# A change to a kernel

A Trainium2 kernel in raw Bass. Each change is traced through the code before it is run; then its result is given, and at the end why.

## The inputs

From the reference program:

~~~python
kernel_name = 'mk_prb_d1_jaxref_r8_c1e1c4'
~~~

The reference program's inputs, by name, type and shape:

~~~text
L0_attn_x: float32 [4, 512, 128]
L0_attn_Wq: float32 [128, 128]
L0_attn_Wk: float32 [128, 128]
L0_attn_Wv: float32 [128, 128]
L0_attn_Wo: float32 [128, 128]
L0_attn_W_down_kv: float32 [128, 32]
L0_attn_W_up_k: float32 [32, 128]
L0_attn_W_up_v: float32 [32, 128]
L0_ffn_Wr: float32 [8, 128]
L0_ffn_br: float32 [8]
L0_ffn_W1: float32 [8, 512, 128]
L0_ffn_b1: float32 [8, 512]
L0_ffn_W2: float32 [8, 128, 512]
L0_ffn_b2: float32 [8, 128]
L0_ffn_ln_w: float32 [128]
L0_ffn_ln_b: float32 [128]
~~~

## The kernel

This version passes the check below. Parts that the changes do not touch are left out, as marked.

~~~python
import concourse.bass as bass
from concourse import mybir
from contextlib import ExitStack
fp32 = mybir.dt.float32
bf16 = mybir.dt.bfloat16
i32 = mybir.dt.int32
ALU = mybir.AluOpType
ACT = mybir.ActivationFunctionType
AX = mybir.AxisListType
P = 128
B, S, D = 4, 512, 128
HEADS, HD = 16, 8
LATENT = 32
EXPERTS, F = 8, 512
QT = S // P
TILES = B * QT
PAIRS = B * HEADS
FC = F // P
CLAMP = 10000.0
SCALE = 1.0 / (float(D) ** 0.5 + 1e-8)
SLOTS = 2
SAFE = 64.0
GROUP = 4
GROUPS = PAIRS // GROUP
UNITS = 2 * PAIRS
QUADS = UNITS // GROUP
SCORE_SLOTS = 3
OUT_BANK, TURN_BANK = 6, 7
TURN_AFTER = 4 * GROUP + 1
HALVES = ((0, 3), (1, 2))
PARTS = 3
PRODUCTS = [(0, 0), (0, 1), (1, 0), (0, 2), (2, 0), (1, 1)]
ROW_STEP = 12
TOP = 2
WORK = (TOP * TILES * P + EXPERTS * (P - 1)) // P
Y_PAIRS = (WORK + 1) // 2
PANEL = 2 * F + D + FC
VW = HD + 1
VL = D + EXPERTS
VL_TILES = 3
VL_BANKS = -(-TILES // VL_TILES)
X_SLOTS = 8
HOT = 8
UNIT = 2 * S
NORM_ROWS = 32
CHAIN = dict(identity=(0, D), wk=(D, 2 * D), wv=(2 * D, 3 * D), w_down=(3 * D, 3 * D + LATENT))
CHAIN_WIDE = 3 * D + LATENT
REST = {}
REST_WIDE = 0
for _name, _wide in (("wq", D), ("wo", D), ("b_router", EXPERTS), ("ln_w", D), ("ln_b", D), ("below", P),
                     ("counting", P), ("place", 1), ("earlier", EXPERTS * EXPERTS), ("tile_of", TOP * TILES),
                     ("head_ones", NORM_ROWS), ("ranking", EXPERTS)):
    REST[_name] = (REST_WIDE, REST_WIDE + _wide)
    REST_WIDE += _wide
def build(nc, x_tiles, chain, w_up, w_router, rest, weights, decay, fold, mend, out):
    with ExitStack() as ctx:
        def sb(name, shape, dt=fp32):
            return ctx.enter_context(nc.sbuf_tensor(name, shape, dt))
        def sem(name):
            return ctx.enter_context(nc.semaphore(name))
        x_sb = sb("x_sb", [P, TILES, D])
        xn = x_sb
        xnT = sb("xnT", [D, TILES * P])
        chain_sb = sb("chain_sb", [P, CHAIN_WIDE])
        ident, wkT, wvT, wdown = (chain_sb[:, a:z] for a, z in CHAIN.values())
        rest_sb = sb("rest_sb", [P, REST_WIDE])
        wq_cols, wo_sb, b_router, ln_w, ln_b, below, counting, place, earlier, tile_of, head_ones, ranking = (
            rest_sb[:, a:z] for a, z in REST.values())
        wup_sb = sb("wup_sb", [LATENT, 2 * D])
        wlatT_sb = sb("wlatT_sb", [LATENT, D])
        wk_rec = sb("wk_rec", [D, D])
        wvl = sb("wvl", [D, VL])
        y_rows = sb("y_rows", [P, 2, 2, D])
        shared = sb("shared", [P, 8192])
        probs_fast = shared[:].rearrange("p (q g n) -> p q g n", q=2, g=GROUP)
        x_rows = shared[:, 0:X_SLOTS * D].rearrange("p (a d) -> p a d", d=D)
        norm_test = shared[:, UNIT:UNIT + S]
        hidden = shared[:, 2 * UNIT:3 * UNIT].rearrange("p (a c s) -> p a c s", a=2, c=FC)
        x_cols = shared[:, 3 * UNIT:3 * UNIT + 2 * P].rearrange("p (a s) -> p a s", a=2)
        panel = shared[:, 8 * UNIT - 4 * PANEL:8 * UNIT].rearrange("p (a w) -> p a w", a=4)
        panels = sb("panels", [P, EXPERTS, PANEL])
        flat = panels[:].rearrange("p e w -> p (e w)")
        gathered = flat[:, 0:TOP * TILES * D].rearrange("p (c t d) -> p c t d", c=TOP, d=D)
        z = flat[:, TOP * TILES * D:(TOP + 1) * TILES * D].rearrange("p (t d) -> p t d", d=D)
        x_again = xnT[:].rearrange("p (t d) -> p t d", t=TILES)
        stats = sb("stats", [P, TILES, 6])
        mv = sb("mv", [P, TILES, 2])
        std = sb("std", [P, TILES])
        rstd = sb("rstd", [P, TILES])
        shift = sb("shift", [P, TILES])
        newton = sb("newton", [P, 3, TILES])
        logits = sb("logits", [P, TILES, EXPERTS])
        chosen = sb("chosen", [P, TOP, TILES, EXPERTS])
        first, second = chosen[:, 0], chosen[:, 1]
        pick = sb("pick", [P, TILES, EXPERTS])
        top = sb("top", [P, 8, TILES])
        minus_half = top[:, 3, 0:QT]
        all_ones, below_b = sb("all_ones", [P, P], bf16), sb("below_b", [P, P], bf16)
        sel = sb("sel", [P, TILES, EXPERTS], bf16)
        count_i = sb("count_i", [P, EXPERTS], i32)
        ends = sb("ends", [P, 3, EXPERTS])
        over = sb("over", [P, EXPERTS, EXPERTS])
        out_heads = sb("out_heads", [P, S])
        running = out_heads[:, 0:P].rearrange("p (t e) -> p t e", t=TILES)
        placed = out_heads[:, 2 * P:4 * P].rearrange("p (a t e) -> p a t e", a=TOP, t=TILES)
        owner_f = sb("owner_f", [1, WORK, EXPERTS])
        slot_f = sb("slot_f", [P, TOP * TILES])
        slot_i = sb("slot_i", [P, TOP * TILES], i32)
        y_row = sb("y_row", [P, TOP * TILES], i32)
        parts_i = sb("parts_i", [P, 2, TOP * TILES], i32)
        parts_b = sb("parts_b", [P, 2, TOP * TILES], bf16)
        counting_b = sb("counting_b", [P, P], bf16)
        tile_of_b = sb("tile_of_b", [P, TOP * TILES], bf16)
        source_t = sb("source_t", [P, WORK])
        source_i = sb("source_i", [P, WORK], i32)
        owner_sum = sb("owner_sum", [1, WORK])
        owner = sb("owner", [1, WORK], i32)
        qT_sb = sb("qT_sb", [D, TILES * P])
        kT_sb = sb("kT_sb", [D, TILES * P])
        v_sb = sb("v_sb", [P, TILES, HEADS, VW])
        attn = qT_sb[:].rearrange("p (t h d) -> p t h d", t=TILES, h=HEADS)
        fold_sb = sb("fold_sb", [P, 2, S])
        mend_sb = sb("mend_sb", [P, S])
        ones_b = sb("ones_b", [P, NORM_ROWS], bf16)
        norm_max = sb("norm_max", [P, 2])
        norm_ok = sb("norm_ok", [P, 2])
        k_norm_max = sb("k_norm_max", [P, 2])
        bound = sb("bound", [NORM_ROWS, 4])
        verdict = sb("verdict", [P, 2])
        verdict_row = sb("verdict_row", [1, 4])
        flag = sb("flag", [1, 1], i32)
        folded = sb("folded", [P, S])
        parts = sb("parts", [P, 2, PARTS, S], bf16)
        inv_fast = sb("inv_fast", [P, QT, GROUP, 1])
        stacked = sb("stacked", [P, 2, 2, HEADS, S], bf16)
        q_rows, k_rows = stacked[:, 0], stacked[:, 1]
        stacked_words = stacked[:].rearrange("p a b h s -> p a b (h s)").bitcast(fp32)
        places = panel.rearrange("p a w -> p (a w)").bitcast(bf16)
        lane_hot = places[:, 0:TOP * TILES * P].rearrange("p (n l) -> p n l", l=P)
        tile_hot = places[:, TOP * TILES * P:TOP * TILES * (P + 3 * WORK)].rearrange("p (n a j) -> p n a j", a=3, j=WORK)
        squares = xnT[:].bitcast(bf16).rearrange("p (n s) -> p n s", s=S)
        words = stacked[:].rearrange("p a b h s -> p (a b h s)").bitcast(fp32)
        spot = [0]
        def take(n, size, part=P):
            a = words[0:part, spot[0]:spot[0] + n * size].rearrange("p (n s) -> p n s", n=n)
            spot[0] += n * size
            return a
        decay_sb = take(QT, S)
        q_head, k_head = take(SLOTS, S, HD), take(SLOTS, S, HD)
        clipped, decayed, probs, probsT = (take(SLOTS, S) for _ in range(4))
        row_max = sb("row_max", [P, SLOTS])
        neg_max = sb("neg_max", [P, SLOTS])
        row_sum = sb("row_sum", [P, SLOTS])
        inv_sum = sb("inv_sum", [P, SLOTS])
        acc = xn
        attnT = kT_sb[:].rearrange("p (t f) -> p t f", t=TILES)
        ps = ctx.enter_context(nc.psum_tensor("ps", [P, 8, 512], fp32))
        q_scr = nc.dram_tensor("q_scr", (PAIRS, HD, S), fp32, kind="Internal").ap()
        k_scr = nc.dram_tensor("k_scr", (PAIRS, HD, S), fp32, kind="Internal").ap()
        xn_scr = nc.dram_tensor("xn_scr", (P * TILES, D), fp32, kind="Internal").ap()
        y_scr = nc.dram_tensor("y_scr", (P * WORK, D), fp32, kind="Internal").ap()
        y_tiles = y_scr.rearrange("(p j) d -> p j d", j=WORK)
        x_in = [sem(f"x_in{b}") for b in range(B)]
        chain_in, rest_in, fold_in, weights_in, decay_in = (
            sem(n) for n in ("chain_in", "rest_in", "fold_in", "weights_in", "decay_in"))
        scratch_out, stored, xn_out, x_back = (sem(n) for n in ("scratch_out", "stored", "xn_out", "x_back"))
        head_in = [sem(f"head_in{u}") for u in range(SLOTS)]
        dve, gen_step = sem("dve_step"), sem("gen_step")
        var_ready, std_ready, rstd_ready, xn_ready, xn_scaled = (
            sem(n) for n in ("var_ready", "std_ready", "rstd_ready", "xn_ready", "xn_scaled"))
        prep_psum, prep_copied, xnT_psum, xnT_ready = (
            sem(n) for n in ("prep_psum", "prep_copied", "xnT_psum", "xnT_ready"))
        qk_psum, vl_psum, qk_ready, v_ready, logits_ready = (
            sem(n) for n in ("qk_psum", "vl_psum", "qk_ready", "v_ready", "logits_ready"))
        ones_set, below_cast, casts_ready, v_ones, rows_clear = (
            sem(n) for n in ("ones_set", "below_cast", "casts_ready", "v_ones", "rows_clear"))
        gap_ready, gap_exp, weights_ready = sem("gap_ready"), sem("gap_exp"), sem("weights_ready")
        sel_ready, prefix_psum, rows_ready, tiles_hot, lanes_hot, source_psum, source_ready = (
            sem(n) for n in ("sel_ready", "prefix_psum", "rows_ready", "tiles_hot", "lanes_hot", "source_psum", "source_ready"))
        scores_ready, scores_read, max_ready, probs_ready = (
            sem(n) for n in ("scores_ready", "scores_read", "max_ready", "probs_ready"))
        probsT_psum, probsT_ready, attn_psum, attn_read = (
            sem(n) for n in ("probsT_psum", "probsT_ready", "attn_psum", "attn_read"))
        x_tile_in = [sem(f"x_tile_in{u}") for u in range(X_SLOTS)]
        y_out = [sem(f"y_out{u}") for u in range(2)]
        y_back = [sem(f"y_back{b}") for b in range(B)]
        xT_psum, xT_read, panel_ready, hT_psum, hidden_ready, y_psum, y_read = (
            sem(n) for n in ("xT_psum", "xT_read", "panel_ready", "hT_psum", "hidden_ready", "y_psum", "y_read"))
        combine_step, acc_ready = sem("combine_step"), sem("acc_ready")
        squares_ready, norms_psum, norms_read, checks_ready, checks_psum, flag_ready = (
            sem(n) for n in ("squares_ready", "norms_psum", "norms_read", "checks_ready", "checks_psum", "flag_ready"))
        parts_ready = [sem("q_parts_ready"), sem("k_parts_ready")]
        rows_in = [sem(f"rows_in{u}") for u in range(2)]
        pool_step = sem("pool_step")
        fast_scores, fast_fixed, fast_probs, fast_used, fast_heads, fast_outT, fast_done, fast_step, out_clear = (
            sem(n) for n in ("fast_scores", "fast_fixed", "fast_probs", "fast_used", "fast_heads",
                             "fast_outT", "fast_done", "fast_step", "out_clear"))
        attnT_psum, attnT_ready, wo_psum, z_var, z_root, z_scaled, xb_step, rest_step, rest_ready, out_ready = (
            sem(n) for n in ("attnT_psum", "attnT_ready", "wo_psum", "z_var", "z_root", "z_scaled",
                             "xb_step", "rest_step", "rest_ready", "out_ready"))
        STATS_AT = (40, 62, 84, 93)
        SCALE_AT = (65, 87, 96, 103)
        PROJECT_GROUPS = (9, 11, 13)
        PROJECT_AT = [TURN_AFTER + 2 * GROUP * group + 4 for group in PROJECT_GROUPS] + [UNITS + 3 * GROUP + 1]
        MULTIPLY_AT = [n + 2 for n in PROJECT_AT]
        def batch_at(n, units, step=0):
            return units.index(n - step) if n - step in units else None
        def head_rows(ap, b):
            return ap[:, b * S:(b + 1) * S]
        def vl_place(t):
            return t // VL_TILES, t % VL_TILES * VL
        NORMS_AT, VERDICT_AT, CHECK_AT, FLAG_AT = 3, 5, 6, 8
        Y_BANKS = (6, 7)
        block = ctx.enter_context(nc.Block())
        @block.gpsimd
        def _(pool):
            for side in range(2):
                nc.gpsimd.memset(stacked_words[:, side, 0, :], 0.0).then_inc(rows_clear, 1)
            nc.gpsimd.memset(all_ones[:], 1.0).then_inc(ones_set, 1)
            nc.gpsimd.memset(v_sb[:, :, :, HD:VW], 1.0).then_inc(v_ones, 1)
            nc.gpsimd.memset(minus_half, -0.5).then_inc(xb_step, 1)
            pool.wait_ge(rest_in, 16)
            nc.gpsimd.tensor_copy(below_b[:], below).then_inc(below_cast, 1)
            nc.gpsimd.tensor_copy(ones_b[:], head_ones).then_inc(casts_ready, 1)
            nc.gpsimd.tensor_copy(counting_b[:], counting).then_inc(casts_ready, 1)
            nc.gpsimd.tensor_copy(tile_of_b[:], tile_of).then_inc(casts_ready, 1)
            def split(b):
                pool.wait_ge(fold_in, 2 * 16)
                for side, kept in enumerate((qT_sb, kT_sb)):
                    pool.wait_ge(qk_ready, 2 * b + side + 1)
                    if b:
                        pool.wait_ge(rows_in[(b - 1) % 2], len(PRODUCTS) * 2 * 16 * ((b - 1) // 2 + 1))
                    steps, whole = 2 * (2 * b + side), PARTS * b
                    nc.gpsimd.tensor_tensor(folded[:], kept[:, b * S:(b + 1) * S], fold_sb[:, side, :], ALU.mult).then_inc(pool_step, 1)
                    pool.wait_ge(pool_step, steps + 1)
                    nc.gpsimd.tensor_copy(parts[:, side, 0, :], folded[:]).then_inc(parts_ready[side], 1)
                    pool.wait_ge(parts_ready[side], whole + 1)
                    nc.gpsimd.tensor_tensor(folded[:], folded[:], parts[:, side, 0, :], ALU.subtract).then_inc(pool_step, 1)
                    pool.wait_ge(pool_step, steps + 2)
                    nc.gpsimd.tensor_copy(parts[:, side, 1, :], folded[:]).then_inc(parts_ready[side], 1)
                    pool.wait_ge(parts_ready[side], whole + 2)
                    nc.gpsimd.tensor_tensor(parts[:, side, 2, :], folded[:], parts[:, side, 1, :], ALU.subtract).then_inc(parts_ready[side], 1)
                    pool.wait_ge(parts_ready[side], whole + 3)
            split(0)
            pool.wait_ge(source_ready, 1)
            pool.wait_ge(xn_out, 16)
            for i in range(WORK):
                if i >= X_SLOTS:
                    pool.wait_ge(xT_psum, i - X_SLOTS + 1)
                nc.gpsimd.indirect_dma_start(x_rows[:, i % X_SLOTS, :], None, xn_scr,
                                             bass.IndirectOffsetOnAxis(ap=source_i[:, i:i + 1], axis=0)).then_inc(x_tile_in[i % X_SLOTS], 16)
            batch_tiles = lambda b: slice(b * QT, (b + 1) * QT)
            wide = lambda row: row.unsqueeze(1).to_broadcast([P, QT, D])
            pool.wait_ge(flag_ready, 1)
            fast = pool.value_load(flag[0:1, 0:1], min_val=0, max_val=1)
            with pool.If(fast == 1):
                split(1)
            pool.wait_ge(x_back, 16)
            for b in range(B):
                nc.gpsimd.tensor_tensor(x_again[:, batch_tiles(b), :], x_again[:, batch_tiles(b), :], wide(ln_b), ALU.add).then_inc(xb_step, 1)
            for u in range(2):
                pool.wait_ge(y_out[u], 16 * (Y_PAIRS // 2))
            pool.wait_ge(y_read, WORK)
            pool.wait_ge(rows_ready, 1)
            pool.wait_ge(weights_ready, 1)
            def gather(b):
                for t in range(b * QT, (b + 1) * QT):
                    for c in range(TOP):
                        n = c * TILES + t
                        nc.gpsimd.indirect_dma_start(gathered[:, c, t, :], None, y_scr,
                                                     bass.IndirectOffsetOnAxis(ap=y_row[:, n:n + 1], axis=0)).then_inc(y_back[b], 16)
            def combine(b):
                pool.wait_ge(y_back[b], TOP * QT * 16)
                tiles = batch_tiles(b)
                for c in range(TOP):
                    nc.gpsimd.tensor_tensor(gathered[:, c, tiles, :], gathered[:, c, tiles, :],
                                            top[:, 6 + c, tiles].unsqueeze(2).to_broadcast([P, QT, D]), ALU.mult).then_inc(combine_step, 1)
                pool.wait_ge(combine_step, b * (TOP + 1) + TOP)
                nc.gpsimd.tensor_tensor(gathered[:, 0, tiles, :], gathered[:, 0, tiles, :], gathered[:, 1, tiles, :],
                                        ALU.add).then_inc(combine_step, 1)
                pool.wait_ge(combine_step, b * (TOP + 1) + TOP + 1)
                nc.gpsimd.tensor_tensor(acc[:, tiles, :], acc[:, tiles, :], gathered[:, 0, tiles, :], ALU.add).then_inc(acc_ready, 1)
            def take_root(b):
                tiles = batch_tiles(b)
                pool.wait_ge(z_var, b + 1)
                nc.gpsimd.tensor_tensor(rstd[:, tiles], newton[:, 0, tiles], minus_half, ALU.pow).then_inc(z_root, 1)
            def finish_rest(b):
                tiles = batch_tiles(b)
                pool.wait_ge(z_scaled, 2 * (b + 1))
                nc.gpsimd.tensor_tensor(z[:, tiles, :], z[:, tiles, :], wide(ln_w), ALU.mult).then_inc(rest_step, 1)
                pool.wait_ge(rest_step, b + 1)
                nc.gpsimd.tensor_tensor(z[:, tiles, :], z[:, tiles, :], x_again[:, tiles, :], ALU.add).then_inc(rest_ready, 1)
            gather(0)
            gather(1)
            combine(0)
            with pool.If(fast == 1):
                split(2)
            gather(2)
            combine(1)
            pool.wait_ge(xb_step, B + 1)
            take_root(0)
            with pool.If(fast == 1):
                split(3)
            gather(3)
            finish_rest(0)
            combine(2)
            take_root(1)
            combine(3)
            finish_rest(1)
            take_root(2)
            take_root(3)
            finish_rest(2)
            finish_rest(3)
        @block.sync
        def _(sp):
            for b in range(B):
                sp.dma_start(x_sb[:, b * QT:(b + 1) * QT, :], x_tiles[:, b * QT:(b + 1) * QT, :]).then_inc(x_in[b], 16)
            sp.dma_start(rest_sb[:], rest).then_inc(rest_in, 16)
            sp.dma_start(fold_sb[:], fold).then_inc(fold_in, 16)
            sp.dma_start(mend_sb[:], mend).then_inc(fold_in, 16)
            sp.dma_start(panels[:], weights).then_inc(weights_in, 16)
            sp.wait_ge(xn_ready, TILES // 2)
            sp.wait_ge(xn_scaled, TILES // 2)
            sp.dma_start(xn_scr.rearrange("(p t) d -> p t d", t=TILES), xn[:]).then_inc(xn_out, 16)
            def stack_rows(b):
                for side in range(2):
                    for part in range(PARTS):
                        sp.wait_ge(parts_ready[side], b * PARTS + part + 1)
                        for n, product in enumerate(PRODUCTS):
                            if product[side] == part:
                                sp.dma_start(stacked[n:n + (HD - 1) * ROW_STEP + 1:ROW_STEP, side, b % 2, :, :],
                                             parts[:, side, part, :]).then_inc(rows_in[b % 2], 16)
            sp.wait_ge(rows_clear, 4)
            stack_rows(0)
            sp.wait_ge(qk_psum, B)
            sp.wait_ge(vl_psum, 1)
            sp.wait_ge(norms_psum, 2)
            sp.dma_start(x_again, x_tiles).then_inc(x_back, 16)
            for pair in range(Y_PAIRS):
                count = min(2, WORK - 2 * pair)
                sp.wait_ge(y_read, 2 * pair + count)
                sp.dma_start(y_tiles[:, 2 * pair:2 * pair + count, :], y_rows[:, pair % 2, 0:count, :]).then_inc(y_out[pair % 2], 16)
            sp.wait_ge(flag_ready, 1)
            fast = sp.value_load(flag[0:1, 0:1], min_val=0, max_val=1)
            sp.wait_ge(rows_in[0], len(PRODUCTS) * 2 * 16)
            with sp.If(fast == 1):
                for b in range(1, B):
                    if b >= 2:
                        sp.wait_ge(fast_scores, 2 * (b - 1) * UNITS // B)
                    stack_rows(b)
            with sp.Else():
                sp.wait_ge(qk_ready, 2 * B)
                sp.dma_start(decay_sb, decay.rearrange("(t p) k -> p t k", p=P)).then_inc(decay_in, 16)
                for sc, src in ((q_scr, qT_sb), (k_scr, kT_sb)):
                    for b in range(B):
                        sp.dma_start(sc[b * HEADS:(b + 1) * HEADS].rearrange("h d s -> d h s"),
                                     head_rows(src, b)).then_inc(scratch_out, 16)
                sp.wait_ge(scratch_out, 2 * B * 16)
                def load_head(pair, u):
                    sp.dma_start(q_head[:, u:u + 1, :], q_scr[bass.ds(pair, 1)].rearrange("a d s -> d a s")).then_inc(head_in[u], 16)
                    sp.dma_start(k_head[:, u:u + 1, :], k_scr[bass.ds(pair, 1)].rearrange("a d s -> d a s")).then_inc(head_in[u], 16)
                for u in range(SLOTS):
                    load_head(u, u)
                with sp.Fori(0, PAIRS // SLOTS - 1) as m:
                    n = m * SLOTS
                    for u in range(SLOTS):
                        sp.wait_ge(scores_ready, (n + (u + 1)) * QT)
                        load_head(n + (SLOTS + u), u)
            for b in range(B):
                sp.wait_ge(out_ready, b + 1)
                sp.dma_start(out[:, b * QT:(b + 1) * QT, :], z[:, b * QT:(b + 1) * QT, :]).then_inc(stored, 16)
            sp.wait_ge(stored, B * 16)
        @block.tensor
        def _(pe):
            pe.wait_ge(chain_in, 3 * 16)
            nc.tensor.matmul(ps[0:LATENT, 0, 0:D], wdown, wkT, start=True, stop=False)
            nc.tensor.matmul(ps[0:LATENT, 0, 0:D], wdown, wvT, start=False, stop=True).then_inc(prep_psum, 1)
            pe.wait_ge(prep_copied, 1)
            nc.tensor.matmul(ps[:, 1, 0:2 * D], wlatT_sb[:], wup_sb[:], start=True, stop=True).then_inc(prep_psum, 1)
            def turn_tokens(b):
                pe.wait_ge(xn_ready, (b + 1) * QT // 2)
                pe.wait_ge(xn_scaled, (b + 1) * QT // 2)
                if b >= 2:
                    pe.wait_ge(xnT_ready, b - 1)
                for t in range(QT):
                    last = nc.tensor.transpose(ps[:, 6 + b % 2, t * P:(t + 1) * P], xn[:, b * QT + t, :], ident)
                last.then_inc(xnT_psum, 1)
            def values(b):
                pe.wait_ge(xnT_ready, b + 1)
                for t in range(b * QT, (b + 1) * QT):
                    bank, at = vl_place(t)
                    last = nc.tensor.matmul(ps[:, bank, at:at + VL], xnT[:, t * P:(t + 1) * P], wvl[:], start=True, stop=True)
                if b == B - 1:
                    last.then_inc(vl_psum, 1)
            turn_tokens(0)
            turn_tokens(1)
            pe.wait_ge(prep_copied, 2)
            values(0)
            turn_tokens(2)
            values(1)
            turn_tokens(3)
            values(2)
            values(3)
            def project(b):
                tok = slice(b * S, (b + 1) * S)
                if b:
                    pe.wait_ge(qk_ready, 2 * b)
                nc.tensor.matmul(ps[:, 6, :], wq_cols, xnT[:, tok], start=True, stop=True)
                nc.tensor.matmul(ps[:, 7, :], wk_rec[:], xnT[:, tok], start=True, stop=True).then_inc(qk_psum, 1)
            def norms(round):
                pe.wait_ge(casts_ready, 1)
                pe.wait_ge(squares_ready, 4 * (round + 1))
                pe.wait_ge(v_ready, 3 + round)
                for n in range(4):
                    last = nc.tensor.matmul(ps[NORM_ROWS * n:NORM_ROWS * (n + 1), 2 + round, :], ones_b[:], squares[:, 4 * round + n, :],
                                            start=True, stop=True)
                last.then_inc(norms_psum, 1)
            pe.wait_ge(rest_in, 16)
            project(0)
            pe.wait_ge(ones_set, 1)
            pe.wait_ge(below_cast, 1)
            pe.wait_ge(v_ready, 1)
            pe.wait_ge(sel_ready, 1)
            tiles = ps[:, 0, 0:(TILES + 1) * EXPERTS].rearrange("p (t e) -> p t e", e=EXPERTS)
            nc.tensor.matmul(tiles[:, 0, :], below_b[:], sel[:, 0, :], start=True, stop=True, skip_group_check=True)
            for t in range(TILES):
                last = nc.tensor.matmul(tiles[:, t + 1:, :], all_ones[:], sel[:, t:t + 1, :].to_broadcast([P, TILES - t, EXPERTS]),
                                        start=(t == 0), stop=(t == TILES - 1), skip_group_check=True)
                if t == 0:
                    nc.tensor.matmul(tiles[:, 1:TILES, :], below_b[:], sel[:, 1:, :], start=False, stop=False, skip_group_check=True)
            last.then_inc(prefix_psum, 1)
            project(1)
            project(2)
            pe.wait_ge(v_ready, 2)
            pe.wait_ge(tiles_hot, 2)
            for n in range(TOP * TILES):
                if n % HOT == 0:
                    pe.wait_ge(lanes_hot, n // HOT + 1)
                last = nc.tensor.matmul(ps[:, 1, 0:2 * WORK], lane_hot[:, n, :], tile_hot[:, n, 1:3, :].rearrange("p a j -> p (a j)"),
                                        start=(n == 0), stop=(n == TOP * TILES - 1))
            last.then_inc(source_psum, 1)
            project(3)
            norms(0)
            def turn_places(i):
                pe.wait_ge(x_tile_in[i % X_SLOTS], 16 * (i // X_SLOTS + 1))
                if i < 2:
                    pe.wait_ge(v_ready, 5 + i)
                else:
                    pe.wait_ge(xT_read, i - 1)
                nc.tensor.transpose(ps[:, 4 + i % 2, 0:P], x_rows[:, i % X_SLOTS, :], ident).then_inc(xT_psum, 1)
            def widen(i):
                s = i % 2
                pe.wait_ge(xT_read, i + 1)
                pe.wait_ge(panel_ready, i + 1)
                if i < 2:
                    pe.wait_ge(source_ready, 1)
                else:
                    pe.wait_ge(hidden_ready, i - 1)
                for c in range(FC):
                    last = nc.tensor.matmul(ps[:, s, c * P:(c + 1) * P], panel[:, i % 4, c * P:(c + 1) * P], x_cols[:, s, :],
                                            start=True, stop=True)
                last.then_inc(hT_psum, 1)
            def narrow(i):
                pe.wait_ge(hidden_ready, i + 1)
                if i < 2:
                    pe.wait_ge(qk_ready, 2 * B)
                else:
                    pe.wait_ge(y_read, i - 1)
                for c in range(FC):
                    last = nc.tensor.matmul(ps[:, Y_BANKS[i % 2], 0:D], hidden[:, i % 2, c, :], panel[:, i % 4, F + c * D:F + (c + 1) * D],
                                            start=(c == 0), stop=(c == FC - 1))
                last.then_inc(y_psum, 1)
            for n in range(WORK + 2):
# ... lines 474 to 485 left out
            def turn_attention(b):
                for t in range(QT):
                    last = nc.tensor.transpose(ps[:, TURN_BANK, t * P:(t + 1) * P],
                                               attn[:, b * QT + t, :, :].rearrange("p h d -> p (h d)"), ident)
                last.then_inc(attnT_psum, 1)
            def project_attention(b):
                pe.wait_ge(attnT_ready, b + 1)
                for t in range(QT):
                    last = nc.tensor.matmul(ps[:, TURN_BANK, t * D:(t + 1) * D], attnT[:, b * QT + t, :], wo_sb,
                                            start=True, stop=True)
                last.then_inc(wo_psum, 1)
# ... lines 497 to 499 left out
                def scores(n):
                    group, half, g = n // (2 * GROUP), n // GROUP % 2, n % GROUP
                    b, h = divmod(group * GROUP + g, HEADS)
                    if n % (UNITS // B) == 0:
                        pe.wait_ge(rows_in[b % 2], (b // 2 + 1) * len(PRODUCTS) * 2 * 16)
                    if n >= SCORE_SLOTS:
                        pe.wait_ge(fast_probs, n - SCORE_SLOTS + 1)
                    for k in range(2):
                        keys = HALVES[half][k] * P
                        nc.tensor.matmul(ps[:, 2 * (n % SCORE_SLOTS) + k, :], k_rows[:, b % 2, h, keys:keys + P],
                                         q_rows[:, b % 2, h, :], start=True, stop=True).then_inc(fast_scores, 1)
# ... lines 511 to 532 left out
                def turn(group):
                    pe.wait_ge(fast_heads, group + 1)
                    if group:
                        pe.wait_ge(fast_done, group)
                    if group - 1 in PROJECT_GROUPS:
                        pe.wait_ge(out_ready, PROJECT_GROUPS.index(group - 1) + 1)
                    for t in range(QT):
                        last = nc.tensor.transpose(ps[:, TURN_BANK, t * P:(t + 1) * P], out_heads[:, t * P:(t + 1) * P], ident)
                    last.then_inc(fast_outT, 1)
# ... lines 542 to 556 left out
            with pe.Else():
                pe.wait_ge(y_read, WORK)
                def pair_scores(pair, u, t):
                    s = t % SLOTS
                    nc.tensor.matmul(ps[:, s, :], q_head[:, u, t * P:(t + 1) * P], k_head[:, u, :],
                                     start=True, stop=True).then_inc(scores_ready, 1)
                def transposes(s):
                    for k in range(QT):
                        last = nc.tensor.transpose(ps[:, 2 + s, k * P:(k + 1) * P], probs[:, s, k * P:(k + 1) * P], ident[:])
                    last.then_inc(probsT_psum, 1)
                def pair_outputs(b, h, s):
                    for k in range(QT):
                        last = nc.tensor.matmul(ps[:, 4 + s, 0:HD], probsT[:, s, k * P:(k + 1) * P],
                                                v_sb[:, bass.ds(b * QT + k, 1), bass.ds(h, 1), 0:HD], start=(k == 0), stop=(k == QT - 1))
                    last.then_inc(attn_psum, 1)
                with pe.Fori(0, B) as b, pe.Fori(0, HEADS // SLOTS) as m:
# ... lines 573 to 601 left out
            def scale_tokens(b):
                for t in range(b * QT + 2, b * QT + QT):
                    nc.scalar.activation(xn[:, t, :], x_sb[:, t, :], ACT.Identity, scale=rstd[:, t:t + 1],
                                         bias=shift[:, t:t + 1]).then_inc(xn_scaled, 1)
# ... lines 606 to 612 left out
            def keep_values(bank):
                first, count = bank * VL_TILES, min(VL_TILES, TILES - bank * VL_TILES)
                nc.scalar.copy(v_sb[:, first:first + count, :, 0:HD],
                               ps[:, bank, 0:count * VL].rearrange("p (k w) -> p k w", w=VL)[:, :, 0:D].rearrange(
                                   "p k (h d) -> p k h d", h=HEADS)).then_inc(v_ready, 1)
            def keep_rows(b):
                act.wait_ge(qk_psum, b + 1)
                nc.scalar.mul(qT_sb[:, b * S:(b + 1) * S], ps[:, 6, :], SCALE).then_inc(qk_ready, 1)
                nc.scalar.copy(kT_sb[:, b * S:(b + 1) * S], ps[:, 7, :]).then_inc(qk_ready, 1)
            def square_rows(b):
                act.wait_ge(qk_ready, 2 * (b + 1))
                for side, kept in enumerate((qT_sb, kT_sb)):
                    nc.scalar.activation(squares[:, 2 * b + side, :], kept[:, b * S:(b + 1) * S], ACT.Square).then_inc(squares_ready, 1)
# ... lines 626 to 636 left out
            def widened(i):
                act.wait_ge(hT_psum, i + 1)
                if i >= 2:
                    act.wait_ge(y_psum, i - 1)
                for c in range(FC):
                    last = nc.scalar.activation(hidden[:, i % 2, c, :], ps[:, i % 2, c * P:(c + 1) * P], ACT.Gelu,
                                                bias=panel[:, i % 4, 2 * F + D + c:2 * F + D + c + 1])
                last.then_inc(hidden_ready, 1)
            for i in range(WORK):
                widened(i)
            def heads(group):
                act.wait_ge(fast_used, 2 * (group + 1))
                if group:
                    act.wait_ge(fast_outT, group)
                nc.scalar.copy(out_heads[:], ps[:, OUT_BANK, :]).then_inc(fast_heads, 1)
            def copy_attention(b):
                act.wait_ge(attnT_psum, b + 1)
                nc.scalar.copy(attnT[:, b * QT:(b + 1) * QT, :],
                               ps[:, TURN_BANK, :].rearrange("p (t f) -> p t f", t=QT)).then_inc(attnT_ready, 1)
# ... lines 656 to 689 left out
        def _(v):
            steps = [0]
            def then(ins):
                steps[0] += 1
                ins.then_inc(dve, 1)
                v.wait_ge(dve, steps[0])
# ... lines 696 to 728 left out
            def top_one(values, largest, onehot):
                ranks = top[:, 2, :]
                then(nc.vector.tensor_reduce(largest, values, AX.X, ALU.max))
                then(nc.vector.tensor_tensor(pick[:], values, largest.unsqueeze(2).to_broadcast([P, TILES, EXPERTS]), ALU.is_equal))
                then(nc.vector.tensor_tensor(pick[:], pick[:], rank, ALU.mult))
                then(nc.vector.tensor_reduce(ranks, pick[:], AX.X, ALU.max))
                then(nc.vector.tensor_tensor(onehot, rank, ranks.unsqueeze(2).to_broadcast([P, TILES, EXPERTS]), ALU.is_equal))
# ... lines 736 to 747 left out
            then(nc.vector.scalar_tensor_tensor(running, ends[:, 2, :].unsqueeze(1).to_broadcast([P, TILES, EXPERTS]), float(P),
                                                ps[:, 0, 0:P].rearrange("p (t e) -> p t e", t=TILES), ALU.mult, ALU.add))
            then(nc.vector.tensor_tensor(placed, chosen[:], running.unsqueeze(1).to_broadcast([P, TOP, TILES, EXPERTS]), ALU.mult))
            then(nc.vector.tensor_reduce(slot_f[:].rearrange("p (c t) -> p c t", c=TOP), placed, AX.X, ALU.add))
            then(nc.vector.tensor_copy(slot_i[:], slot_f[:]))
            nc.vector.tensor_scalar(parts_i[:, 1, :], slot_i[:], 7, None, ALU.logical_shift_right)
            then(nc.vector.tensor_scalar(parts_i[:, 0, :], slot_i[:], P - 1, None, ALU.bitwise_and))
            then(nc.vector.tensor_copy(parts_b[:], parts_i[:]))
            wide = lambda ap, n: ap.unsqueeze(2).to_broadcast([P, n, WORK])
            v.wait_ge(casts_ready, 3)
            then(nc.vector.tensor_tensor(tile_hot[:, :, 0, :], wide(parts_b[:, 1, :], TOP * TILES),
                                         counting_b[:, 0:WORK].unsqueeze(1).to_broadcast([P, TOP * TILES, WORK]), ALU.is_equal))
            nc.vector.tensor_scalar(tile_hot[:, :, 1, :], tile_hot[:, :, 0, :], place, None, ALU.mult).then_inc(tiles_hot, 1)
            nc.vector.tensor_tensor(tile_hot[:, :, 2, :], tile_hot[:, :, 0, :], wide(tile_of_b[:], TOP * TILES), ALU.mult).then_inc(tiles_hot, 1)
            for n in range(0, TOP * TILES, HOT):
                nc.vector.tensor_tensor(lane_hot[:, n:n + HOT, :], parts_b[:, 0, n:n + HOT].unsqueeze(2).to_broadcast([P, HOT, P]),
                                        counting_b[:].unsqueeze(1).to_broadcast([P, HOT, P]), ALU.is_equal).then_inc(lanes_hot, 1)
# ... lines 765 to 774 left out
            def load_panel(i):
                e = v.value_load(owner[0:1, i:i + 1], min_val=0, max_val=EXPERTS - 1)
                if i >= 4:
                    v.wait_ge(y_read, i - 3)
                nc.vector.tensor_copy(panel[:, i % 4:i % 4 + 1, :], panels[:, bass.ds(e, 1), :]).then_inc(panel_ready, 1)
            load_panel(0)
            nc.vector.scalar_tensor_tensor(y_row[:], parts_i[:, 0, :], float(WORK), parts_i[:, 1, :], ALU.mult, ALU.add).then_inc(rows_ready, 1)
            v.wait_ge(gap_exp, 1)
            then(nc.vector.tensor_scalar(top[:, 6, :], top[:, 5, :], 1.0, None, ALU.add))
            then(nc.vector.reciprocal(top[:, 6, :], top[:, 6, :]))
            nc.vector.tensor_tensor(top[:, 7, :], top[:, 5, :], top[:, 6, :], ALU.mult).then_inc(weights_ready, 1)
            def norm_maxima(round):
                v.wait_ge(norms_psum, round + 1)
                then(nc.vector.tensor_scalar(norm_test, ps[:, 2 + round, :], 1e30, None, ALU.is_le))
                nc.vector.tensor_reduce(norm_ok[:, round:round + 1], norm_test, AX.X, ALU.min)
                then(nc.vector.tensor_reduce(norm_max[:, round:round + 1], ps[:, 2 + round, :], AX.X, ALU.max))
            def join_norms():
                low, high = slice(0, NORM_ROWS), slice(2 * NORM_ROWS, 3 * NORM_ROWS)
                nc.vector.tensor_copy(k_norm_max[low, :], norm_max[NORM_ROWS:2 * NORM_ROWS, :])
                then(nc.vector.tensor_copy(k_norm_max[high, :], norm_max[3 * NORM_ROWS:, :]))
                nc.vector.tensor_tensor(bound[:, 0:2], norm_max[low, :], k_norm_max[low, :], ALU.mult)
                nc.vector.tensor_reduce(verdict[:, 0:1], norm_ok[:], AX.X, ALU.min)
                then(nc.vector.tensor_tensor(bound[:, 2:4], norm_max[high, :], k_norm_max[high, :], ALU.mult))
                nc.vector.tensor_reduce(verdict[low, 1:2], bound[:], AX.X, ALU.max).then_inc(checks_ready, 1)
            def decide():
                v.wait_ge(checks_psum, 1)
                nc.vector.tensor_reduce(verdict_row[:, 0:1], ps[0:1, 2, 0:P], AX.X, ALU.min)
                then(nc.vector.tensor_reduce(verdict_row[:, 1:2], ps[0:1, 2, P:P + NORM_ROWS], AX.X, ALU.max))
                then(nc.vector.tensor_scalar(verdict_row[:, 2:3], verdict_row[:, 1:2], SAFE * SAFE, None, ALU.is_le))
                nc.vector.tensor_tensor(flag[:], verdict_row[:, 2:3], verdict_row[:, 0:1], ALU.mult).then_inc(flag_ready, 1)
# ... lines 805 to 828 left out
            def token_stats(b):
                v.wait_ge(acc_ready, b + 1)
                for t in range(b * QT, (b + 1) * QT):
                    last = nc.vector.bn_stats(stats[:, t, :], acc[:, t, :])
                then(last)
            def token_variance(b):
                tiles = range(b * QT, (b + 1) * QT)
                for t in tiles:
                    last = nc.vector.bn_aggr(mv[:, t, :], stats[:, t, :])
                then(last)
                nc.vector.tensor_scalar(newton[:, 0, tiles[0]:tiles[-1] + 1], mv[:, tiles[0]:tiles[-1] + 1, 1], 1e-12, None,
                                        ALU.add).then_inc(z_var, 1)
            def refine_root(b):
                tiles = slice(b * QT, (b + 1) * QT)
                v.wait_ge(z_root, b + 1)
                then(nc.vector.tensor_tensor(newton[:, 2, tiles], rstd[:, tiles], rstd[:, tiles], ALU.mult))
                then(nc.vector.tensor_tensor(newton[:, 2, tiles], newton[:, 2, tiles], newton[:, 0, tiles], ALU.mult))
                then(nc.vector.tensor_scalar(newton[:, 2, tiles], newton[:, 2, tiles], -0.5, 1.5, ALU.mult, ALU.add))
                then(nc.vector.tensor_tensor(rstd[:, tiles], rstd[:, tiles], newton[:, 2, tiles], ALU.mult))
            def scale_tokens(b, pair):
                for t in range(b * QT + 2 * pair, b * QT + 2 * pair + 2):
                    last = nc.vector.tensor_scalar(z[:, t, :], acc[:, t, :], mv[:, t, 0:1], rstd[:, t:t + 1], ALU.subtract, ALU.mult)
                last.then_inc(z_scaled, 1)
            def add_projection(b):
                tiles = slice(b * QT, (b + 1) * QT)
                v.wait_ge(wo_psum, b + 1)
                v.wait_ge(rest_ready, b + 1)
                nc.vector.tensor_tensor(z[:, tiles, :], ps[:, TURN_BANK, :].rearrange("p (t d) -> p t d", d=D), z[:, tiles, :],
                                        ALU.add).then_inc(out_ready, 1)
            def rescale(b):
                refine_root(b)
                for pair in range(2):
                    scale_tokens(b, pair)
# ... lines 862 to 865 left out
                def normalise(group):
                    b, h = divmod(group * GROUP, HEADS)
                    v.wait_ge(fast_outT, group + 1)
                    turned = ps[:, TURN_BANK, :].rearrange("p (t g w) -> p t g w", t=QT, g=GROUP)
                    nc.vector.reciprocal(inv_fast[:], turned[:, :, :, HD:VW]).then_inc(fast_step, 1)
                    v.wait_ge(fast_step, group + 1)
                    nc.vector.tensor_tensor(attn[:, b * QT:(b + 1) * QT, h:h + GROUP, :], turned[:, :, :, 0:HD],
                                            inv_fast[:].to_broadcast([P, QT, GROUP, HD]), ALU.mult).then_inc(fast_done, 1)
# ... lines 874 to 896 left out
            with v.Else():
                v.wait_ge(decay_in, 16)
                base = 0
                LOOP = 3
                with v.Fori(0, B) as b, v.Fori(0, HEADS) as h:
                    n = b * HEADS + h
                    for t in range(QT):
# ... lines 904 to 916 left out
                        v.wait_ge(attn_psum, step + 1)
                        nc.vector.tensor_scalar(attn[:, bass.ds(b * QT + t, 1), bass.ds(h, 1), :], ps[:, 4 + s, 0:HD].unsqueeze(1).unsqueeze(1), inv_sum[:, s:s + 1], None,
                                                ALU.mult).then_inc(attn_read, 1)
                steps[0] = steps_before
# ... lines 921 to 928 left out
NAMES = ["L0_attn_x", "L0_attn_Wq", "L0_attn_Wk", "L0_attn_Wv", "L0_attn_Wo", "L0_attn_W_down_kv",
         "L0_attn_W_up_k", "L0_attn_W_up_v", "L0_ffn_Wr", "L0_ffn_br", "L0_ffn_W1", "L0_ffn_b1",
         "L0_ffn_W2", "L0_ffn_b2", "L0_ffn_ln_w", "L0_ffn_ln_b"]
def kernel(**inputs):
# ... lines 933 to 938 left out
    def by_dim(w):
        return w.reshape(w.shape[0], HEADS, HD).transpose(0, 2, 1).reshape(w.shape[0], D)
    def spread(row):
        return np.broadcast_to(np.asarray(row, np.float32).reshape(1, -1), (P, np.size(row)))
    lanes, counting = np.arange(P, dtype=np.float32), np.arange(P, dtype=np.float32)
    experts = np.arange(EXPERTS)
    columns = dict(
# ... lines 946 to 948 left out
        tile_of=spread(np.tile(np.arange(TILES), TOP)),
        head_ones=np.tile(np.eye(HEADS, NORM_ROWS, dtype=np.float32), (HD, 1)),
# ... lines 951 to 954 left out
    arrays = {
        "x_tiles": x.reshape(TILES, P, D).transpose(1, 0, 2),
        "chain": np.concatenate([np.eye(P, dtype=np.float32), wk.T, wv.T, w_down], axis=1),
        "w_up": np.concatenate([by_dim(up_k), up_v], axis=1),
        "w_router": w_r.T,
        "rest": np.concatenate([columns[name] for name in REST], axis=1),
        "weights": np.concatenate([
            w1.transpose(2, 0, 1),
            w2.reshape(EXPERTS, D, FC, P).transpose(3, 0, 2, 1).reshape(P, EXPERTS, FC * D),
            np.broadcast_to(b2[None], (P, EXPERTS, D)),
            b1.reshape(EXPERTS, FC, P).transpose(2, 0, 1)], axis=2),
        "decay": np.exp(np.float32(-0.01 * 0.01) * np.abs(at[:, None] - at[None, :])),
        "fold": np.broadcast_to(np.stack([np.exp(-rate * place), np.exp(rate * place)]), (P, 2, S)),
# ... lines 968 to 970 left out
    aps = [nc.dram_tensor(n, a.shape, mybir.dt.from_np(a.dtype), kind="ExternalInput").ap() for n, a in arrays.items()]
    out = nc.dram_tensor("out", (P, TILES, D), fp32, kind="ExternalOutput").ap()
# ... lines 973 to 976 left out
~~~

## The check

Each version is built for the chip and then run in the instruction-level simulator with its race detector on. The run must end, and the outputs must be finite and agree with the reference within bounds. A version can fail by a data race, a semaphore race, a deadlock, NaN or inf, wrong values, a read of memory that it has not written, or a refusal by the build. The simulator fills memory that was never written with NaN and refuses most reads of bytes that still belong to an earlier tile.

## Change 1, to the kernel above

~~~diff
--- before.py
+++ after.py
@@ -39,7 +39,7 @@
 VL = D + EXPERTS
 VL_TILES = 3
 VL_BANKS = -(-TILES // VL_TILES)
-X_SLOTS = 8
+X_SLOTS = 4
 HOT = 8
 UNIT = 2 * S
 NORM_ROWS = 32
@@ -183,7 +183,7 @@
             sem(n) for n in ("probsT_psum", "probsT_ready", "attn_psum", "attn_read"))
         x_tile_in = [sem(f"x_tile_in{u}") for u in range(X_SLOTS)]
         y_out = [sem(f"y_out{u}") for u in range(2)]
-        y_back = [sem(f"y_back{b}") for b in range(B)]
+        y_back = [[sem(f"y_back{b}_{u}") for u in range(2)] for b in range(B)]
         xT_psum, xT_read, panel_ready, hT_psum, hidden_ready, y_psum, y_read = (
             sem(n) for n in ("xT_psum", "xT_read", "panel_ready", "hT_psum", "hidden_ready", "y_psum", "y_read"))
         combine_step, acc_ready = sem("combine_step"), sem("acc_ready")
@@ -267,10 +267,13 @@
                 for t in range(b * QT, (b + 1) * QT):
                     for c in range(TOP):
                         n = c * TILES + t
+                        if t > b * QT:
+                            pool.wait_ge(y_back[b][c], 16 * (t - b * QT))
                         nc.gpsimd.indirect_dma_start(gathered[:, c, t, :], None, y_scr,
-                                                     bass.IndirectOffsetOnAxis(ap=y_row[:, n:n + 1], axis=0)).then_inc(y_back[b], 16)
+                                                     bass.IndirectOffsetOnAxis(ap=y_row[:, n:n + 1], axis=0)).then_inc(y_back[b][c], 16)
             def combine(b):
-                pool.wait_ge(y_back[b], TOP * QT * 16)
+                for c in range(TOP):
+                    pool.wait_ge(y_back[b][c], QT * 16)
                 tiles = batch_tiles(b)
                 for c in range(TOP):
                     nc.gpsimd.tensor_tensor(gathered[:, c, tiles, :], gathered[:, c, tiles, :],
~~~

### Trace

1. The hunks.
 - `X_SLOTS = 8` becomes 4. This shrinks the `x_rows` view of `shared`, the list `x_tile_in`, the index `i % X_SLOTS` and the lag in `pool.wait_ge(xT_psum, i - X_SLOTS + 1)`, and raises the wait value `i // X_SLOTS + 1` from trip 4 on.
 - `y_back` becomes a 4 by 2 nested list.
 - `gather` waits on `y_back[b][c]` before each tile after a batch's first, and increments that semaphore.
 - `combine` waits on both semaphores of the batch.

2. Space of `x_rows`. The view `shared[:, 0:X_SLOTS * D]` covers columns 0 to 511 instead of 0 to 1023. The neighbouring views `norm_test` (1024 to 1535), `hidden` (2048 to 3071) and `x_cols` (3072 to 3327) start at `UNIT` multiples, not at `X_SLOTS`, so none moves. Columns 512 to 1023 fall idle here. The two printed indexers of `x_rows` both use `i % X_SLOTS`, at most 3. No access leaves the view.

3. Slot reuse. WORK is (2·16·128 + 8·127)//128 = 5112//128 = 39. Trips 0 to 3 issue freely. Trip 4 writes slot 0 after `xT_psum >= 1`; trip 20 writes slot 0 after 17; trip 38 writes slot 2 after 35.
 Could a gather overwrite rows still being read? `nc.tensor.transpose(ps[:, 4 + i % 2, 0:P], x_rows[:, i % X_SLOTS, :], ident).then_inc(xT_psum, 1)` increments on the reader itself, and TensorE matmuls complete in program order. The value 17 therefore means that transpose 16, the last reader of slot 0, has finished.

4. Counts of `x_tile_in`. PE waits `16 * (i // X_SLOTS + 1)`: 16 for i = 0, 32 for i = 4, 96 for i = 20 on semaphore 0, and 160 for i = 38 on semaphore 2, which trips 2, 6, ..., 38 raise ten times. Could two transfers share a semaphore in flight? Trip 4 issues after transpose 0, and transpose 0 waited for the full 16. One transfer per semaphore is in flight, which meets the Trainium skill's DMA rule of one semaphore per in-flight slot.

5. Could the shorter lead deadlock? The pool at trip 4 needs transpose 0. That needs `x_tile_in[0] >= 16`, from trip 0, and `v_ready >= 5`. Transpose i from 2 on needs `xT_read >= i - 1`, the copy of an earlier turned tile. The other printed waits around it in PE are `panel_ready`, `source_ready`, `hidden_ready`, `y_read` and `qk_ready`.
 The pool's own contributions before the loop are `casts_ready`, `ones_set`, `below_cast`, `v_ones`, `split(0)` and its `rows_clear` share; all precede trip 0. Later pool signals such as `xb_step` and `acc_ready` serve the tail. `flag_ready` comes from DVE and the pool only consumes it. PE's loop order is partly left out (lines 474 to 485), but `turn_places(i)` asks only for gather i, whose predecessor in need is transpose i − 4. No printed cycle exists.

6. Source data. Later issue means `source_i` and `xn_scr` are read later. `source_i` is written once before `source_ready`, and the only printed writer of `xn_scr` is the store behind `xn_out`. The later issue meets no new writer there.

7. `y_back` names. The comprehension makes `y_back0_0` to `y_back3_1`, all distinct. Eight replace four, while `x_tile_in` drops from eight to four: the total of semaphores is unchanged. Both printed users, `gather` and `combine`, index twice. A use in left-out lines cannot be checked.

8. `gather` by hand, batch 0. At t = 0, c = 0 and 1 issue without a wait. At t = 1, c = 0 waits `y_back[0][0] >= 16`, then issues; c = 1 waits `y_back[0][1] >= 16`. At t = 3 each waits 48. Batch 3: t = 12 issues freely, t = 13 waits 16, t = 15 waits 48, since `16 * (t - b * QT)` counts within the batch and the semaphores are per batch.
 Each awaited increment comes from a gather already issued by the same queue, so the wait ends. One transfer per semaphore is in flight, so each intermediate value has a single meaning.

9. `combine`. `for c in range(TOP): pool.wait_ge(y_back[b][c], QT * 16)` asks for 64, which four gathers give exactly. The multiply reading `gathered[:, c, tiles, :]` follows both waits, covering all eight transfers. Calls run gather 0, gather 1, combine 0, gather 2, combine 1, gather 3, combine 2, combine 3, so each wait follows its gathers. The guards before `gather(0)` (`y_out`, `y_read`, `rows_ready`, `weights_ready`) are intact.

10. Tail stalls. The added waits delay `split(2)`, `split(3)` and the root work. They depend only on DMA completion, not on PE, ACT or DVE, so they lengthen the run without closing a cycle. No operand changed dtype or engine.

11. Weighing. The riskiest access is gather i into a slot freed after only four tiles; `pool.wait_ge(xT_psum, i - X_SLOTS + 1)` closes it. The nested semaphores balance at 64 each. No printed line supports a fault, and the forecast is a pass, with the unseen PE loop order and unseen uses of `y_back` as the remaining risk.

Verdict before the run: it passes the check (chance of passing: 95 in 100).

### Result

The version passed the check. It also gave the right result on a Trainium2 chip.

## Why change 1 passed

A near version failed with a semaphore race:

~~~text
SemaphoreRace: Pool (I-296) waits for semaphore $160 y_back0 >= 16, which can be met by Pool (I-290) (incremented it to 16) and also by Pool (I-293) (incremented it to 32): on hardware the wait may pass after either.
~~~

From that version to this one:

~~~diff
--- before.py
+++ after.py
@@ -184,5 +184,5 @@
         x_tile_in = [sem(f"x_tile_in{u}") for u in range(X_SLOTS)]
         y_out = [sem(f"y_out{u}") for u in range(2)]
-        y_back = [sem(f"y_back{b}") for b in range(B)]
+        y_back = [[sem(f"y_back{b}_{u}") for u in range(2)] for b in range(B)]
         xT_psum, xT_read, panel_ready, hT_psum, hidden_ready, y_psum, y_read = (
             sem(n) for n in ("xT_psum", "xT_read", "panel_ready", "hT_psum", "hidden_ready", "y_psum", "y_read"))
@@ -267,11 +267,12 @@
                 for t in range(b * QT, (b + 1) * QT):
                     for c in range(TOP):
-                        n, before = c * TILES + t, TOP * (t - b * QT) + c
-                        if before >= 2:
-                            pool.wait_ge(y_back[b], 16 * (before - 1))
+                        n = c * TILES + t
+                        if t > b * QT:
+                            pool.wait_ge(y_back[b][c], 16 * (t - b * QT))
                         nc.gpsimd.indirect_dma_start(gathered[:, c, t, :], None, y_scr,
-                                                     bass.IndirectOffsetOnAxis(ap=y_row[:, n:n + 1], axis=0)).then_inc(y_back[b], 16)
+                                                     bass.IndirectOffsetOnAxis(ap=y_row[:, n:n + 1], axis=0)).then_inc(y_back[b][c], 16)
             def combine(b):
-                pool.wait_ge(y_back[b], TOP * QT * 16)
+                for c in range(TOP):
+                    pool.wait_ge(y_back[b][c], QT * 16)
                 tiles = batch_tiles(b)
                 for c in range(TOP):
~~~

The place most open to breakage is the throttled `gather`, where a wait now falls between indirect DMAs that feed one batch. In this version `pool.wait_ge(y_back[b][c], 16 * (t - b * QT))` stands before each issue after the first of a chain, and the issue raises the same `y_back[b][c]`. So at most one transfer per semaphore is in flight: 16 can come only from the chain's first gather, 32 only from its second, and `combine` takes 64 from each of the two.

The near version kept one semaphore per batch and waited `16 * (before - 1)` with two gathers outstanding. At `before = 2` it waited for 16 while gathers 0 and 1 were both in flight on `y_back0`. The message says so: the wait for 16 can be met by I-290 or by I-293.

The rule comes from the message and agrees with the Trainium skill's DMA page: where a wait takes a partial count while two DMAs are in flight, one semaphore per in-flight slot, since two DMAs sharing one can fill each other's count. The four-slot `x_rows` ring holds by `pool.wait_ge(xT_psum, i - X_SLOTS + 1)`, with one transfer per `x_tile_in` at a time.

The trace in hindsight. Step 8 decided it: each chain's wait precedes its next issue, so one transfer per semaphore is in flight and 16, 32 and 48 each have one meaning. Step 9's 64 per semaphore, step 3's slot reuse (WORK 39, trip 38 in slot 2 after 35) and step 4's ten gathers on semaphore 2 recount correctly. Step 5 slips: it counts `xb_step` only among the later pool signals, though `nc.gpsimd.memset(minus_half, -0.5).then_inc(xb_step, 1)` raises it first before trip 0; the verdict does not rest on this. Step 5 rested partly on the left-out PE loop, and step 7 on unseen uses of `y_back`; the passing run settles both doubts for the simulator, and the stated right result on a Trainium2 chip agrees.

To carry over. When a change throttles DMAs by waiting on partial counts of a completion semaphore, check that each increment which such a wait does not count is ordered after the wait or after the increments that it counts; otherwise give each outstanding chain its own.
